# A change to a kernel

A Trainium2 kernel in Tile. Each change is traced through the code before it is run; then its result is given, and at the end why.

## The inputs

From the reference program:

~~~python
kernel_name = 'mk_xattn_ffn_d4_seqx_r8_2e6fd9'
~~~

The reference program's inputs, by name, type and shape:

~~~text
x: float32 [16, 128, 128]
ctx_1024: float32 [16, 128, 128]
mask_BxS2_bk0: bool [16, 128]
L0_xattn_wq: float32 [128, 128]
L0_xattn_bq: float32 [128]
L0_xattn_wk: float32 [128, 128]
L0_xattn_bk: float32 [128]
L0_xattn_wv: float32 [128, 128]
L0_xattn_bv: float32 [128]
L0_xattn_wo: float32 [128, 128]
L0_xattn_bo: float32 [128]
L0_ffn_w_r1: float32 [128, 32]
L0_ffn_b_r1: float32 [32]
L0_ffn_w_r2: float32 [32, 8]
L0_ffn_b_r2: float32 [8]
L0_ffn_w_h1: float32 [128, 32]
L0_ffn_b_h1: float32 [32]
L0_ffn_w_h2: float32 [32, 1]
L0_ffn_b_h2: float32 [1]
L0_ffn_expert_w1: float32 [8, 256, 64]
L0_ffn_expert_b1: float32 [8, 64]
L0_ffn_expert_w2: float32 [8, 64, 384]
L0_ffn_expert_b2: float32 [8, 384]
L0_ffn_w_s1: float32 [256, 64]
L0_ffn_b_s1: float32 [64]
L0_ffn_w_s2: float32 [64, 384]
L0_ffn_b_s2: float32 [384]
L0_ffn_shared_weight: float32 []
L0_ffn_w_f1: float32 [128, 256]
L0_ffn_b_f1: float32 [256]
L0_ffn_w_f2: float32 [256, 128]
L0_ffn_b_f2: float32 [128]
L0_ffn_integration_weight: float32 [128]
L0_ffn_mu: float32 [128]
L1_xattn_Wq: float32 [128, 128]
L1_xattn_bq: float32 [128]
L1_xattn_Wk: float32 [128, 128]
L1_xattn_bk: float32 [128]
L1_xattn_Wv: float32 [128, 128]
L1_xattn_bv: float32 [128]
L1_xattn_Wo: float32 [128, 128]
L1_xattn_bo: float32 [128]
L1_xattn_w1: float32 [64, 3]
L1_xattn_b1: float32 [64]
L1_xattn_w2: float32 [64, 64]
L1_xattn_b2: float32 [64]
L1_xattn_w3: float32 [1, 64]
L1_xattn_b3: float32 [1]
L1_ffn_router_w: float32 [128, 14]
L1_ffn_w1: float32 [14, 128, 256]
L1_ffn_b1: float32 [14, 256]
L1_ffn_w2: float32 [14, 256, 128]
L1_ffn_b2: float32 [14, 128]
L2_xattn_Wq1: float32 [128, 128]
L2_xattn_Wk1: float32 [128, 128]
L2_xattn_Wv1: float32 [128, 128]
L2_xattn_Wq2: float32 [128, 128]
L2_xattn_Wk2: float32 [128, 128]
L2_xattn_Wv2: float32 [128, 128]
L2_xattn_fc1_w: float32 [128, 128]
L2_xattn_fc1_b: float32 [128]
L2_xattn_fc2_w: float32 [128, 128]
L2_xattn_fc2_b: float32 [128]
L2_xattn_ln1_g: float32 [128]
L2_xattn_ln1_b: float32 [128]
L2_xattn_ln2_g: float32 [128]
L2_xattn_ln2_b: float32 [128]
L2_xattn_ln3_g: float32 [128]
L2_xattn_ln3_b: float32 [128]
L2_ffn_w_q: float32 [2048, 128]
L2_ffn_keys: float32 [8, 32, 2, 128]
L2_ffn_expert_down: float32 [1024, 128]
L2_ffn_expert_up: float32 [1024, 128]
L2_ffn_norm_w: float32 [128]
L3_xattn_Wq: float32 [128, 128]
L3_xattn_Wk: float32 [128, 128]
L3_xattn_Wv: float32 [128, 128]
L3_xattn_Wo: float32 [128, 128]
L3_xattn_bo: float32 [128]
L3_ffn_weight: float32 [128, 128]
L3_ffn_gate_w: float32 [8, 128]
L3_ffn_lora_U: float32 [8, 16, 128]
L3_ffn_lora_V: float32 [8, 128, 16]
~~~

## The kernel

This version passes the check below. Parts that the changes do not touch are left out, as marked.

~~~python
import math
from contextlib import ExitStack, nullcontext
import numpy as np
import concourse.bass as bass
import concourse.tile as tile
from concourse import mybir
from concourse._compat import with_exitstack
F32 = mybir.dt.float32
BF16 = mybir.dt.bfloat16
U8 = mybir.dt.uint8
U32 = mybir.dt.uint32
I32 = mybir.dt.int32
AF = mybir.ActivationFunctionType
ALU = mybir.AluOpType
AX = mybir.AxisListType
P = 128
NB = 16
GB = 4
NG = NB // GB
GT = GB * P
BIG = 1.0e30
ST = NB // 2
TILES = ST + 13
EW = 514
def _column(b):
    return np.reshape(b, (P, 1))
def _row(v):
    return np.broadcast_to(np.reshape(v, (1, -1)), (P, np.size(v)))
def _tall(a):
    return np.concatenate([a, np.zeros((P - a.shape[0], a.shape[1]), np.float32)])
def _packs(i):
# ... lines 32 to 122 left out
    packs["f2"] = [
# ... lines 124 to 128 left out
        ("sel", -np.concatenate([
            np.repeat(np.eye(32), 32, 1), np.tile(np.eye(32), (1, 32)), np.zeros((64, 1024)),
# ... lines 131 to 146 left out
        at, place = 0, {}
# ... lines 148 to 157 left out
def build(ctx: ExitStack, tc: tile.TileContext, x, ctxt, mask, packs, cols, out):
    nc = tc.nc
    PS = bass.MemoryType.PSUM
    const = ctx.enter_context(tc.tile_pool(name="const", bufs=1))
    weights = ctx.enter_context(tc.tile_pool(name="weights", bufs=1))
    dram = ctx.enter_context(tc.tile_pool(name="dram", bufs=1, space=bass.MemoryType.DRAM))
    small = ctx.enter_context(tc.tile_pool(name="small", bufs=4))
    psm = ctx.enter_context(tc.tile_pool(name="psm", bufs=2, space=PS))
    pss = ctx.enter_context(tc.tile_pool(name="pss", bufs=3, space=PS))
    X = const.tile([P, NB, P], F32, name="X")
    sb = {}
    widest = {k: max(packs[name].shape[1] for name in packs if name[0] == k) for k in "af"}
    def load(name):
        n = packs[name].shape[1]
        if name == "c":
            t = const.tile([P, n], F32, name="consts")
        else:
            t = weights.tile([P, widest[name[0]]], F32, name=f"weights_{name[0]}")
        nc.sync.dma_start(t[:, :n], packs[name])
        for key, (n, c, w) in cols[name].items():
            sb[f"{name}.{key}"] = t[:n, c : c + w]
    load("c")
    mask_sb = const.tile([P, NB * P], U8, name="mask_sb")
    mk = const.tile([P, NB], U8, name="mk")
    for n in range(NG):
        gb = slice(n * GB, (n + 1) * GB)
        nc.scalar.dma_start(X[:, gb, :], x.rearrange("b s d -> s b d")[:, gb, :])
        if n == 0:
            nc.scalar.dma_start(mask_sb, mask.rearrange("b s -> (b s)").partition_broadcast(P))
# ... lines 187 to 189 left out
    identb = const.tile([P, P], BF16, name="identb")
    nc.vector.tensor_copy(identb, ident)
    minus_half = const.tile([P, GB], F32, name="minus_half")
    nc.gpsimd.memset(minus_half, -0.5)
    def ps1(name):
        return psm.tile([P, 512], F32, tag="m", name=name)
    def ps2(name):
        return pss.tile([P, 2, 512], F32, tag="s", name=name)
    def mm(o, lhsT, rhs, start=True, stop=True):
        return nc.tensor.matmul(o, lhsT=lhsT, rhs=rhs, start=start, stop=stop)
    def rsqrt(o, v, eps, factor=None):
        w = v.shape[-1]
        ve = small.tile([P, w], F32, tag="rs_v")
        if factor is None:
            nc.vector.tensor_scalar_add(ve, v, eps)
        else:
            nc.vector.tensor_scalar(ve, v, factor, eps, ALU.mult, ALU.add)
        nc.gpsimd.tensor_tensor(o, ve, minus_half[:, :w], ALU.pow)
    def moments(xin, eps=1e-5, factor=None):
        st = small.tile([P, GB, 6], F32, tag="ln_st")
        mv = small.tile([P, GB, 2], F32, tag="ln_mv")
        for b in range(GB):
            nc.vector.bn_stats(st[:, b, :], xin[:, b, :])
            nc.vector.bn_aggr(mv[:, b, :], st[:, b, :])
        rstd = small.tile([P, GB], F32, tag="ln_rstd")
        rsqrt(rstd, mv[:, :, 1], eps, factor)
        return mv, rstd
    def layernorm(o, xin, eps=1e-5, factor=None):
        mv, rstd = moments(xin, eps, factor)
        for b in range(GB):
            last = nc.vector.tensor_scalar(
                o[:, b, :], xin[:, b, :], mv[:, b, 0:1], rstd[:, b : b + 1], ALU.subtract, ALU.mult
            )
        return last
    def transposed(o, xin, copy=None):
        pt = ps1("pt")
        for b in range(GB):
            nc.tensor.transpose(pt[:, b * P : (b + 1) * P], xin[:, b, :], ident)
        (copy or nc.scalar.copy)(o, pt)
    ctxT = const.tile([P, NB * P], F32, name="ctxT")
    arrivals = ExitStack()
    ctx_pool = arrivals.enter_context(tc.tile_pool(name="ctx", bufs=1, side="right"))
    ctx_sb = []
    for n in range(NG):
        t = ctx_pool.tile([P, GB, P], F32, name=f"ctx_sb{n}")
# ... lines 235 to 238 left out
    def grp(n):
        return slice(n * GB, (n + 1) * GB), slice(n * GT, (n + 1) * GT)
    nmss = []
    for j in range(2):
        nm = const.tile([P, 4, 4, 32], BF16, name=f"nms{j}")
        nc.gpsimd.memset(nm, 0.0)
        nmss.append(nm)
    parts = const.tile([P, 4, P], BF16, name="parts")
    ones = const.tile([P, P], BF16, name="ones")
    nc.gpsimd.memset(ones, 1.0)
    for b in range(GB):
        nc.vector.tensor_scalar_mul(parts[:, b], ones, sb["c.parts"][:, b : b + 1])
    issue = mybir.DependencyInfo(mybir.DependencyClass.NoSync, mybir.DependencyReason.DATA)
    def heads_attention(pk, scale, keep=None, cmask=None, cmaskT=None, warm=False, arrive=None,
                        finished=None, between=None):
        w = {k: sb[f"{pk}.{k}"] for k in cols[pk]}
        before = 6
        ahead = 11 if warm else 5
        alive = (ahead + 3) // GB + 1
        spread = before + 1 if warm else 3
        chain = []
        with tc.tile_pool(name=f"at_{pk}", bufs=2) as wk:
            if "qb" in w:
                qb = wk.tile([P, 1], F32, name="qb_s", bufs=1)
                nc.vector.tensor_scalar_mul(qb, w["qb"], scale)
            Vs = []
            for j in range(2):
                v = wk.tile([P, GB, 4, 160], F32, name=f"V{j}", bufs=1)
                nc.gpsimd.memset(v.rearrange("p b r x -> p (b r x)"), 0.0)
                Vs.append(v)
            group = {}
            def mmo(*args, **kw):
                ins = mm(*args, **kw).ins
                if chain:
                    tc.add_manual_dep(ins, chain[-1].name, issue, reason="order")
                chain.append(ins)
            def begin_norm(n):
                if arrive:
                    arrive(n, group[n - 1]["last"].ins if n else None)
                gb, _ = grp(n)
                xn = wk.tile([P, GB, P], F32, name="xn", bufs=1)
                with tc.issue_after(group[n - 1]["last"].ins) if n else nullcontext():
                    last = layernorm(xn, X[:, gb, :])
                nc.gpsimd.tensor_add(
                    X[:, gb, :], X[:, gb, :], w["bo"].unsqueeze(1).to_broadcast([P, GB, P])
                )
                group[n] = {"xn": xn, "nm": wk.tile([P, GB, 16], F32, name="nm", bufs=alive)}
                pk = ps1("pk")
                mm(pk, w["wk"], ctxT[:, grp(n)[1]])
                K = wk.tile([P, GT], F32, name="K", bufs=alive)
                with nullcontext() if n else tc.issue_after(last.ins):
                    if keep is not None:
                        nc.vector.scalar_tensor_tensor(
                            K, pk, w["kb"], mask_sb[:, grp(n)[1]], ALU.add, ALU.mult
# ... lines 293 to 297 left out
                    Kb = wk.tile([P, 4, GT], F32, name="Kb", bufs=1)
# ... lines 299 to 301 left out
            def begin_turn(n):
                xT = wk.tile([P, GT], F32, name="xT", bufs=1)
                transposed(xT, group[n]["xn"])
                group[n]["xT"] = xT
            def begin_queries(n):
# ... lines 307 to 309 left out
                Q = wk.tile([P, GT], F32, name="Q")
# ... lines 311 to 315 left out
                if warm:
                    for k, t in (("sq", Q), ("sk", d["K"])):
                        d[k] = wk.tile([P, GB], F32, name=f"t_{k}", bufs=alive)
# ... lines 319 to 321 left out
            def begin_blocks(n):
                Qb = wk.tile([P, 4, GT], F32, name="Qb", bufs=(spread + 3) // GB + 1)
                for g in range(4):
                    nc.scalar.activation(
                        Qb[:, g, :], group[n]["Q"], AF.Identity, scale=sb["c.gmask"][:, g : g + 1]
                    )
                group[n]["Qb"] = Qb
            def begin_values(n):
                V = Vs[n % 2]
# ... lines 331 to 344 left out
                group[n]["oT"] = wk.tile([P, GT], F32, name="oT")
# ... lines 346 to 369 left out
            def split(n, nm):
# ... lines 371 to 373 left out
                rest = wk.tile([P, GB, 4, 4], F32, name="rest", bufs=1)
# ... lines 375 to 382 left out
            def turn(n):
                pm = psm.tile([P, 1024], BF16, tag="m", name="pm")
                for g in range(4):
                    nc.tensor.transpose(
                        pm[:, g * P : (g + 1) * P],
                        nmss[n % 2][:, g].rearrange("p r j -> p (r j)"), identb,
                    )
                rows = wk.tile([P, 4, P], BF16, name="rows")
                nc.scalar.copy(rows.rearrange("p g q -> p (g q)"), pm[:, :512])
                group[n]["rows"] = rows
# ... lines 393 to 408 left out
            def over_keys(o, left, pTs):
                for g in range(4):
                    for r in range(4):
                        mmo(o[32 * r : 32 * r + 32], left(r, g),
                            pTs[r // 2][:, r % 2, g * P : (g + 1) * P], start=g == 0, stop=g == 3)
            def block_of_ones(r, g):
                return sb["c.sums"][:, 32 * g : 32 * g + 32]
            def inverse(s):
                y = wk.tile([P, P], F32, name="inv")
                nc.vector.reciprocal(y, s)
                return y
            def squared(i):
                Es = []
                for st in shifted(i):
                    E = wk.tile([P, 2, 512], F32, name="pT", bufs=6)
                    nc.scalar.activation(E, st, AF.Exp, scale=8.0**-0.5)
                    E2 = wk.tile([P, 2, 512], F32, name="E2", bufs=2)
                    nc.gpsimd.tensor_mul(E2, E, E)
                    Es.append((E, E2))
                return zip(*Es)
            def measured(i, Es, E2s):
                n, b = divmod(i, GB)
                if b == 0:
                    group[n]["var"] = wk.tile([P, GB], F32, name="t_var")
# ... lines 433 to 441 left out
            def apply_temperatures(n):
# ... lines 443 to 448 left out
                F = wk.tile([P, 3, 16, GB], F32, name="t_F", bufs=1)
# ... lines 450 to 458 left out
                h1 = wk.tile([64, 64], F32, name="t_h1", bufs=1)
# ... lines 460 to 462 left out
                h2 = wk.tile([64, 64], F32, name="t_h2", bufs=1)
# ... lines 464 to 466 left out
                c = wk.tile([P, 16, GB], F32, name="t_c", bufs=1)
# ... lines 468 to 473 left out
                own = wk.tile([P, 16, GB], F32, name="t_own", bufs=1)
                nc.vector.tensor_mul(own, c, hm)
                c2 = small.tile([P, GB], F32, tag="t_c2")
# ... lines 477 to 480 left out
            def exponents(i):
                pTs = []
                for st in shifted(i):
                    pT = wk.tile([P, 2, 512], F32, name="pT", bufs=6 if warm else 4)
                    if keep is not None:
                        nc.scalar.activation(pT, st, AF.Exp, bias=keep[1][:, i : i + 1])
                    else:
                        nc.scalar.activation(pT, st, AF.Exp)
                    pTs.append(pT)
                return pTs
            def weighted(i, pTs):
                n, b = divmod(i, GB)
                V, oT = Vs[n % 2], group[n]["oT"]
                av = ps1("av").rearrange("p (k q) -> p k q", k=4)
                over_keys(av[:, 0], lambda r, g: V[:, b, r, 32 * g : 32 * g + 32], pTs)
                over_keys(av[:, 1], block_of_ones, pTs)
                nc.vector.tensor_mul(oT[:, b * P : (b + 1) * P], av[:, 0], inverse(av[:, 1]))
                if warm and b == GB - 1:
                    lo = wk.tile([P, GT], F32, name="xT", bufs=1)
                    nc.vector.tensor_scalar_min(lo, oT, 0.0)
                    nc.vector.scalar_tensor_tensor(oT, oT, 0.0, lo, ALU.max, ALU.add)
            def finish(n):
                gb, _ = grp(n)
                oT = group.pop(n)["oT"]
                po = ps1("po")
                for b in range(GB):
                    mm(po[:, b * P : (b + 1) * P], oT[:, b * P : (b + 1) * P], w["wo"])
                nc.vector.tensor_add(X[:, gb, :], X[:, gb, :], po.rearrange("p (b d) -> p b d", b=GB))
            def due(at, of=GB):
                n, b = divmod(at, of)
                return n if b == 0 and 0 <= n < NG else None
# ... lines 512 to 542 left out
    def layer0_attention():
        w = {k: sb[f"a0.{k}"] for k in cols["a0"]}
        with tc.tile_pool(name="mask", bufs=1) as pool:
            pen = pool.tile([P, NB * P], BF16, name="pen")
            out = pool.tile([P, NB], F32, name="keys_out")
            def arrive(n, last):
                gt = grp(n)[1]
                transposed(ctxT[:, gt], ctx_sb[n])
                nc.scalar.activation(
                    pen[:, gt], mask_sb[:, gt], AF.Identity, bias=w["pen"][:, 1:2],
                    scale=w["pen"][:, 0:1],
                )
                if n == 1:
                    with tc.issue_after(last):
                        nc.vector.tensor_scalar(out, mk, 1.0e5, -1.0e5, ALU.mult, ALU.add)
            heads_attention("a0", 8.0**-0.5, keep=(pen, out), arrive=arrive)
        arrivals.close()
    def layer0_ffn():
        w = {k: sb[f"f0.{k}"] for k in cols["f0"]}
        HT = GT // 2
        with tc.tile_pool(name="f0w", bufs=2) as wk:
            sw = wk.tile([P, 2], F32, name="sw", bufs=1)
# ... lines 565 to 567 left out
            half = wk.tile([P, 2], F32, name="half", bufs=1)
            nc.vector.tensor_scalar_mul(half[:, 0:1], w["iw"], 0.5)
            nc.vector.tensor_scalar_mul(half[:, 1:2], w["b_h2"], 0.5)
            mid = wk.tile([P, 1], F32, name="mid", bufs=1)
            nc.gpsimd.memset(mid, 0.5)
            selm = wk.tile([P, 4 * P], BF16, name="selm", bufs=1)
            nc.vector.tensor_copy(selm, w["selm"])
            eb2 = wk.tile([P, 384], BF16, name="eb2", bufs=1)
# ... lines 576 to 582 left out
            for j in range(2):
                Ts.append(wk.tile([P, 2, GB, 4, 32], F32, name=f"T{j}", bufs=1))
                nc.gpsimd.memset(Ts[j].rearrange("p k b t e -> p (k b t e)"), 0.0)
                T32s.append(wk.tile([P, 2, GT], F32, name=f"T32{j}", bufs=1))
                T16s.append(wk.tile([P, 2, GT], BF16, name=f"T16{j}", bufs=1))
                hss.append(wk.tile([P, HT], F32, name=f"hs{j}", bufs=1))
                hhs.append(wk.tile([P, HT], F32, name=f"hh{j}", bufs=1))
# ... lines 590 to 592 left out
                Ws.append(wk.tile([P, 3, GT], F32, name=f"W{j}", bufs=1))
                nc.vector.tensor_copy(Ws[j][:, 2, :], sw[:, 0:1].to_broadcast([P, GT]))
            group = {}
            def routing(n):
                gb, _ = grp(n)
                xn = wk.tile([P, GB, P], F32, name="xn", bufs=1)
                layernorm(xn, X[:, gb, :])
                yield
                I = wk.tile([P, GT], F32, name="I0")
# ... lines 602 to 605 left out
                hr = wk.tile([32, GT], F32, name="hr", bufs=1)
# ... lines 607 to 611 left out
                L = wk.tile([P, GB, 8], F32, name="L")
# ... lines 613 to 618 left out
                gt = wk.tile(sh, F32, name="gt", bufs=1)
                eq = wk.tile(sh, F32, name="eq", bufs=1)
# ... lines 621 to 627 left out
                rank = wk.tile([P, GB, 8], F32, name="rank")
                nc.vector.tensor_reduce(rank, gt, AX.X, ALU.add)
                top = wk.tile([P, GB], F32, name="top")
                nc.vector.tensor_reduce(top, L, AX.X, ALU.max)
                E = wk.tile([P, GB, 8], F32, name="E")
                nc.vector.tensor_sub(E, L, top.unsqueeze(2).to_broadcast([P, GB, 8]))
                nc.scalar.activation(E, E, AF.Exp)
                T = Ts[n % 2]
# ... lines 636 to 641 left out
                own = wk.tile([P, GB, 8], F32, name="own")
                nc.vector.tensor_add(own, T[:, 0, :, 3, :8], T[:, 1, :, 3, :8])
                den = wk.tile([P, GB], F32, name="den")
# ... lines 645 to 661 left out
                M = wk.tile([P, 2, 4, GT], BF16, name="M")
# ... lines 663 to 675 left out
            def step(j, I, v, T16, M, W):
# ... lines 677 to 682 left out
                hm = wk.tile([P, 2, 4, HT], F32, name="hm")
                for c in range(0, 4, 2):
# ... lines 685 to 690 left out
                    he = wk.tile([P, 2, HT], F32, name="he")
# ... lines 692 to 697 left out
                def control(part):
                    ds_ = slice(part * P, (part + 1) * P)
                    pc = ps2("pc").rearrange("p r (k t) -> p (r k) t", k=2)
                    mm(pc[:, 2, :], w["ws2"][:, ds_], hs)
                    for c in range(4):
                        at = c * 384 + part * P
                        mm(pc[:, :2, :], w["ew2"][:, at : at + P], hm[:, :, c, :], start=c == 0,
                           stop=False)
                    mm(pc[:, :2, :], eb2[:, ds_], T16, start=False)
                    return pc[:, :3, :]
                def three(name):
                    return wk.tile([P, 3, HT], F32, name=name)
                def thrice(t):
                    return t.unsqueeze(1).to_broadcast([P, 3, HT])
                err = wk.tile([P, HT], F32, name="err")
# ... lines 713 to 730 left out
                vn = wk.tile([P, HT], F32, name="vn", bufs=4)
# ... lines 732 to 736 left out
                u = wk.tile([P, HT], F32, name="u")
                nc.vector.tensor_add(u, g[:, 0, :], g[:, 1, :])
                nc.vector.tensor_add(u, u, g[:, 2, :])
                xn = wk.tile([P, HT], F32, name="xnext")
# ... lines 741 to 745 left out
                hf = wk.tile([P, 2, HT], F32, name="hf")
# ... lines 747 to 754 left out
                halt = wk.tile([P, HT], F32, name="halt")
# ... lines 756 to 759 left out
                refined = wk.tile([P, HT], F32, name="refined")
# ... lines 761 to 764 left out
                In = wk.tile([P, HT], F32, name="In", bufs=4)
# ... lines 766 to 798 left out
    tables = [
        {k: dram.tile([TILES * P, P], F32, name=f"{k}{j}") for k in ("rows", "outs")}
        for j in range(2)
    ]
    zero = const.tile([P, P], F32, name="zero")
    nc.gpsimd.memset(zero, 0.0)
    def clear_tables():
        for d in tables:
            nc.sync.dma_start(
                d["rows"].rearrange("(t p) d -> p t d", p=P),
                zero.unsqueeze(1).to_broadcast([P, TILES, P]),
            )
    def layer1_ffn(wk):
        w = {k: sb[f"f1.{k}"] for k in cols["f1"]}
        earlier = wk.tile([P, P], BF16, name="earlier", bufs=1)
        nc.vector.tensor_copy(earlier, w["earlier"])
        state = []
        for j in range(2):
            d = dict(tables[j])
            d["xn"] = wk.tile([P, ST, P], F32, name="xn", bufs=1)
            d["H"] = wk.tile([P, ST, 14], BF16, name="H")
            d["S"] = wk.tile([P, ST + 1, 14], BF16, name="S")
            nc.vector.memset(d["S"][:, 0, :], 0.0)
            d["prob"] = wk.tile([P, ST], F32, name="prob")
            state.append(d)
        def routing(n):
# ... lines 825 to 830 left out
            xT = wk.tile([P, GT], F32, name="xT", bufs=1)
# ... lines 832 to 837 left out
            L = wk.tile(sh, F32, name="L")
            nc.vector.tensor_copy(L, pl.rearrange("p (b e) -> p b e", b=GB))
            top = small.tile([P, GB], F32, tag="top")
            nc.vector.tensor_reduce(top, L, AX.X, ALU.max)
            nc.vector.tensor_sub(L, L, top.unsqueeze(2).to_broadcast(sh))
            lead = wk.tile(sh, F32, name="lead")
            nc.vector.tensor_single_scalar(lead, L, 0.0, ALU.is_equal)
            nc.vector.tensor_mul(lead, lead, w["at"].unsqueeze(1).to_broadcast(sh))
            first = small.tile([P, GB], F32, tag="first")
# ... lines 847 to 854 left out
        def places(k):
            d = state[k]
            H, S = d["H"], d["S"]
            N = ST * 14
# ... lines 859 to 862 left out
            full = wk.tile([P, 14, ST], F32, name="full", bufs=1)
# ... lines 864 to 867 left out
            count = small.tile([P, 14], F32, tag="count")
            nc.vector.tensor_reduce(count, full, AX.X, ALU.add)
            below = wk.tile([P, 14, 14], F32, name="below", bufs=1)
# ... lines 871 to 874 left out
            at = small.tile([P, 14], F32, tag="at")
            nc.vector.tensor_reduce(at, below, AX.X, ALU.add)
            sh = [P, ST, 14]
            row = wk.tile(sh, F32, name="row", bufs=1)
# ... lines 879 to 883 left out
            pos = wk.tile([P, ST], F32, name="pos")
            nc.vector.tensor_reduce(pos, row, AX.X, ALU.add)
            place = wk.tile([P, ST], U32, name="place")
# ... lines 887 to 898 left out
            upto = wk.tile([1, TILES, 14], F32, name="upto", bufs=1)
# ... lines 900 to 903 left out
            ex = wk.tile([1, TILES], F32, name="ex")
            nc.vector.tensor_reduce(ex, upto, AX.X, ALU.add)
            where = wk.tile([1, TILES], I32, name="where")
# ... lines 907 to 909 left out
        def biases(k):
            d = state[k]
            H = d["H"]
            for m in range(2):
# ... lines 914 to 917 left out
                HT = wk.tile([P, GT], F32, name="xT", bufs=1)[:14]
# ... lines 919 to 925 left out
        def add(i, p, y):
            nc.vector.scalar_tensor_tensor(X[:, i, :], y, p, X[:, i, :], ALU.mult, ALU.add)
        def tiles(k):
# ... lines 929 to 933 left out
            for t in range(0, TILES, 3):
                of = wk.tile([P, 3, P], F32, name="of", bufs=3)
# ... lines 936 to 942 left out
                for r in range(3):
                    wt = wk.tile([P, EW], F32, name="wt", bufs=3)
# ... lines 945 to 949 left out
                rT = wk.tile([P, 3 * P], F32, name="rT", bufs=3)
                nc.scalar.copy(rT, pt[:, : 3 * P])
                ph = ps2("ph").rearrange("p u (c x) -> p (u c) x", c=2)
                hs = [wk.tile([P, 2, P], F32, name="h", bufs=4) for _ in range(3)]
# ... lines 954 to 967 left out
                y = wk.tile([P, 3 * P], F32, name="rT", bufs=3)
# ... lines 969 to 971 left out
        def back(k):
            d = state[k]
            gs = [wk.tile([P, GB, P], F32, name="g", bufs=2) for _ in range(2)]
# ... lines 975 to 985 left out
    def layer2_attention(wk):
        w = {k: sb[f"a2.{k}"] for k in cols["a2"]}
        scale = 8.0**-0.5
        sh = [P, GB, P]
        causal_mask = wk.tile(sh, BF16, name="causal_mask", bufs=1)
        nc.vector.tensor_copy(causal_mask, sb["c.causal"].unsqueeze(1).to_broadcast(sh))
        causal_mask = causal_mask.rearrange("p b k -> p (b k)")
        nought = wk.tile([P, 1], BF16, name="nought", bufs=1)
        nc.vector.memset(nought, 0.0)
        shift = wk.tile([P, 1], F32, name="shift", bufs=1)
# ... lines 996 to 999 left out
        A = wk.tile([P, 2, P], F32, name="A", bufs=1)
        nc.scalar.copy(A.rearrange("p k d -> p (k d)"), pw[:, : 2 * P])
        def tokens(tag, bufs):
            return wk.tile(sh, F32, name=tag, bufs=bufs)
        def features(tag, bufs):
            return wk.tile([P, GT], F32, name=tag, bufs=bufs)
        def projected(o, pp, weight, right):
            mm(pp, weight, right)
            nc.scalar.copy(o, pp)
            return o
        def values(o, pp, left, weight):
            for b in range(GB):
                bs = slice(b * P, (b + 1) * P)
                mm(pp[:, bs], left[:, bs], weight)
            nc.scalar.copy(o, pp)
            return o
        def summed(left, right, more):
            pz = ps1("pz")
            for b in range(GB):
                bs = slice(b * P, (b + 1) * P)
                mm(pz[:, bs], left[:, bs], right(bs), stop=False)
                nc.tensor.matmul(
                    pz[:, bs], lhsT=more[:, bs], rhs=ident, start=False, stop=True, is_transpose=True
                )
            return pz.rearrange("p (b d) -> p b d", b=GB)
        def weights(qT, kT, causal):
            pe = ps2("pe")
            e, few = pe[:, 0, :], pe[:, 1, : 2 * GB]
            for b in range(GB):
                mm(few[:, b : b + 1], kT[:, b * P : (b + 1) * P], qT[:, b * P : b * P + 1])
            yield
            mm(e, identb, causal_mask if causal else nought.to_broadcast([P, GT]), stop=False)
            for b in range(GB):
                bs = slice(b * P, (b + 1) * P)
                mm(e[:, bs], qT[:, bs], kT[:, bs], start=False, stop=False)
            seen = small.tile([P, GB], BF16, tag="seen")
# ... lines 1036 to 1039 left out
            gone = small.tile([P, GB], BF16, tag="gone")
            nc.vector.tensor_scalar(gone, few[:, GB:], w["key"], -BIG, ALU.is_le, ALU.mult)
            yield
            for b in range(GB):
# ... lines 1044 to 1047 left out
            top = small.tile([P, GB], F32, tag="top")
            nc.vector.tensor_reduce(top, e.rearrange("p (b k) -> p b k", b=GB), AX.X, ALU.max)
            nc.vector.tensor_scalar(top, top, -0.1 * BIG, -scale, ALU.max, ALU.mult)
            yield
            E = tokens("E", 3)
            total = small.tile([P, GB], F32, tag="total")
            for b in range(GB):
                nc.scalar.activation(
                    E[:, b, :], e[:, b * P : (b + 1) * P], AF.Exp, bias=top[:, b : b + 1], scale=scale,
                    accum_out=total[:, b : b + 1],
                )
            yield
            nc.vector.reciprocal(total, total)
            for b in range(GB):
                nc.scalar.mul(E[:, b, :], E[:, b, :], total[:, b : b + 1])
            yield
            return E
        def turned(E):
            pT = features("T", 9)
            transposed(pT, E)
            return pT
        def centred(r):
            mv, rstd = moments(r)
            yield
            low = small.tile([P, GB], F32, tag="low")
            nc.vector.scalar_tensor_tensor(low, mv[:, :, 0], -1.0, rstd, ALU.mult, ALU.mult)
            x = tokens("x", 4)
            for b in range(GB):
                nc.scalar.activation(
                    x[:, b, :], r[:, b, :], AF.Identity, bias=low[:, b : b + 1],
                    scale=rstd[:, b : b + 1],
                )
            return x
        def normed(x, *kinds):
            pt = ps1("pt")
            for b in range(GB):
                nc.tensor.transpose(pt[:, b * P : (b + 1) * P], x[:, b, :], ident)
            outs = []
            for gain, b in kinds:
                xT = features("T", 9)
                nc.scalar.activation(xT, pt, AF.Identity, bias=b, scale=gain)
                outs.append(xT)
            return outs
        context = {}
        def prepare(n):
            cT = ctxT[:, grp(n)[1]]
            k2 = projected(features("k2", 4), ps1("pk2"), A[:, 1, :], cT)
            yield
            context[n] = k2, values(features("v2", 4), ps1("pv2"), cT, w["Wv2"])
            yield
        def chain(n):
            gb, _ = grp(n)
            mv, rstd = moments(X[:, gb, :])
            yield
            x = tokens("x", 4)
            for b in range(GB):
                nc.vector.tensor_scalar(
                    x[:, b, :], X[:, n * GB + b, :], mv[:, b, 0:1], rstd[:, b : b + 1],
                    ALU.subtract, ALU.mult,
                )
            nc.gpsimd.tensor_add(X[:, gb, :], X[:, gb, :], w["ln3_b"].unsqueeze(1).to_broadcast(sh))
            yield
            xT = features("T", 9)
            transposed(xT, x)
            yield
            q = projected(features("q", 2), ps1("pq"), A[:, 0, :], xT)
            yield
            v = values(features("v", 2), ps1("pv"), xT, w["Wv1"])
            E = yield from weights(q, xT, True)
            pT = turned(E)
            yield
            r = summed(pT, lambda bs: v[:, bs], xT)
            yield
            x = yield from centred(r)
            yield
            xT, = normed(x, (w["ln1_gT"], w["ln1_bT"]))
            yield
            k2, v2 = context[n]
            E = yield from weights(xT, k2, False)
            pT = turned(E)
            yield
            r = summed(pT, lambda bs: v2[:, bs], xT)
            yield
            x = yield from centred(r)
            yield
            xT, more = normed(x, (w["ln2_gT"], w["ln2_bT"]), (w["ln2_gT"], shift))
            yield
            pp = ps1("pp")
            mm(pp, w["fc1_w"], xT)
            h = features("T", 9)
            nc.scalar.activation(h, pp, AF.Relu, bias=w["fc1_bT"])
            yield
            r = summed(h, lambda bs: w["fc2_w"], more)
            yield
            mv, rstd = moments(r)
            for b in range(GB):
                nc.vector.scalar_tensor_tensor(
                    r[:, b, :], r[:, b, :], mv[:, b, 0:1], w["ln3_g"], ALU.subtract, ALU.mult
                )
            yield
            for b in range(GB):
                at = X[:, n * GB + b, :]
                nc.vector.scalar_tensor_tensor(
                    at, r[:, b, :], rstd[:, b : b + 1], at, ALU.mult, ALU.add
                )
            yield
        return prepare, chain
    def layer2_ffn(wk):
        w = {k: sb[f"f2.{k}"] for k in cols["f2"]}
        none = wk.tile([P, 512], BF16, name="none", bufs=1)
        nc.gpsimd.memset(none, 0.0)
        whole = wk.tile([P, P], F32, name="whole", bufs=1)
        nc.gpsimd.memset(whole, 0.0)
        pk = ps1("pk")
        for c in range(16):
            mm(pk[:, c * 32 : (c + 1) * 32], w["w_q"][:, c * P : (c + 1) * P],
               w["keys"][:, c * 32 : (c + 1) * 32])
        keys = wk.tile([P, 512], F32, name="keys", bufs=1)
        nc.vector.tensor_copy(keys, pk)
        nc.vector.tensor_reduce(
            whole[:, :64], keys.rearrange("p (h k) -> p k h", h=8), AX.X, ALU.add
        )
        group = {}
        def begin(n):
            gb, _ = grp(n)
            xn = wk.tile([P, GB, P], F32, name="xn", bufs=1)
            layernorm(xn, X[:, gb, :], 1e-6 * 1e-5, 1.0 + 1e-6)
            xT = wk.tile([P, GT], F32, name="xT")
            transposed(xT, xn, lambda o, i: nc.scalar.mul(o, i, w["norm_w"]))
            pt = ps1("pt")
            mm(pt, whole, xT)
            tT = wk.tile([P, GT], F32, name="tT")
            nc.scalar.copy(tT, pt)
            group[n] = xT, tT
        def gelus(i):
            n, b = divmod(i, GB)
            pg = ps2("pg")
            for c in range(8):
                mm(pg[:, c // 4, c % 4 * P : (c % 4 + 1) * P], w["down"][:, c * P : (c + 1) * P],
                   group[n][0][:, b * P : (b + 1) * P])
            G = wk.tile([P, 8, P], F32, name="G")
            nc.scalar.activation(G, pg.rearrange("p r (c t) -> p (r c) t", c=4), AF.Gelu)
            return G
        def similar(i):
            n, b = divmod(i, GB)
            psim = ps1("psim")
            mm(psim, group[n][0][:, b * P : (b + 1) * P], keys)
            sim = wk.tile([P, 8, 2, 32], F32, name="sim", bufs=3)
            nc.scalar.copy(sim.rearrange("p h s k -> p (h s k)"), psim)
            return sim
        def thresholds(sim):
            best = wk.tile([P, 8, 2, 8], F32, name="best")
            for h in range(8):
                for s_ in range(2):
                    nc.vector.max(best[:, h, s_, :], sim[:, h, s_, :])
                if h % 2:
                    yield
            sums = wk.tile([P, 8, 8, 8], F32, name="sums", bufs=1)
            sh = [P, 8, 8, 8]
            nc.gpsimd.tensor_add(
                sums, best[:, :, 0, :].unsqueeze(3).to_broadcast(sh),
                best[:, :, 1, :].unsqueeze(2).to_broadcast(sh),
            )
            yield
            m8 = wk.tile([P, 8, 8], F32, name="m8")
            for h in range(8):
                nc.vector.max(m8[:, h, :], sums[:, h].rearrange("p a b -> p (a b)"))
                if h in (3, 6):
                    yield
            out = wk.tile([P, 8, 8], F32, name="out")
            nc.scalar.activation(out, m8, AF.Relu)
            yield out
        def grid(sim, h):
            C = wk.tile([P, 32, 32], F32, name="C", bufs=9)
            sh = [P, 32, 32]
            nc.gpsimd.tensor_add(
                C, sim[:, h, 0, :].unsqueeze(2).to_broadcast(sh),
                sim[:, h, 1, :].unsqueeze(1).to_broadcast(sh),
            )
            return C
        def opened(i):
            n, b = divmod(i, GB)
            tT = group[n][1][:, b * P : (b + 1) * P]
            pc = ps2("pc")
            for r in range(2):
                mm(pc[:, r, :], none[:, :P], none, start=True, stop=False)
            for k in range(8):
                mm(pc[:, k // 4, k % 4 * P : (k % 4 + 1) * P], w["sel"][:, k * P : (k + 1) * P], tT,
                   start=False, stop=False)
            return pc
        def taken(pc, h, C, m8):
            at = C.rearrange("p i j -> p (i j)")
            nc.vector.match_replace(at, m8[:, h, :], at, 0.0)
            for k in range(8):
                nc.tensor.matmul(
                    pc[:, k // 4, k % 4 * P : (k % 4 + 1) * P],
                    lhsT=C[:, 4 * k : 4 * k + 4, :].rearrange("p i j -> p (i j)"), rhs=ident,
                    start=False, stop=h == 7 and k % 4 == 3, is_transpose=True,
                )
        def weighted(pc, G):
            nc.vector.scalar_tensor_tensor(
                G, pc.rearrange("p r (c t) -> p (r c) t", c=4), -1.0, G, ALU.mult, ALU.mult
            )
            return G
        def summed(i, A):
            po = ps1("po")[:, :P]
            for c in range(8):
                mm(po, A[:, c, :], w["up"][:, c * P : (c + 1) * P], start=c == 0, stop=c == 7)
            nc.vector.tensor_add(X[:, i, :], X[:, i, :], po)
# ... lines 1257 to 1259 left out
        for at in range(4):
# ... lines 1261 to 1263 left out
        for i in range(NB):
# ... lines 1265 to 1269 left out
            for h in range(8):
# ... lines 1271 to 1273 left out
                taken(pc, h, Cs.pop(8 * i + h), m8)
                if h == 2 and last is not None:
                    summed(i - 1, last)
                if h == 4:
                    G = gelus(i)
# ... lines 1279 to 1285 left out
    def layers_1_and_2():
        waiting = []
        def step():
            if waiting and next(waiting[0], waiting) is waiting:
                del waiting[0]
        def one(part):
            return next(part, waiting) is not waiting
        def together(*parts):
            parts = list(parts)
            while parts:
                parts = [part for part in parts if one(part)]
                yield
        def after(*parts):
            for part in parts:
                yield from part
        def pairs(part):
            while one(part):
                one(part)
                yield
        with ExitStack() as left:
            with tc.tile_pool(name="f1w", bufs=2, side="right") as wf:
# ... lines 1307 to 1309 left out
                def finished(n):
                    if n < NG - 1:
                        waiting.append(routing(n))
                    if n == 1:
                        waiting.append(places(0))
                    if n == 2:
                        waiting.append(first)
                heads_attention("a1", 1.0, warm=True, finished=finished, between=step)
                load("a2")
                waiting[:] = [part for part in waiting if part is not first]
                for part in waiting:
                    for _ in part:
                        pass
                for _ in together(first, after(routing(NG - 1), places(1), biases(0))):
                    pass
                prepare, attention = layer2_attention(
                    left.enter_context(tc.tile_pool(name="a2w", bufs=2))
                )
                contexts = [prepare(n) for n in range(NG)]
                half = together(
                    attention(0), attention(1), after(*contexts)
                )
                second, others = tiles(1), back(0)
                one(second)
                one(others)
                for _ in together(second, after(others, pairs(half)), biases(1)):
                    pass
                load("f2")
# ... lines 1338 to 1343 left out
            with tc.tile_pool(name="f2w", bufs=2, side="right") as wk:
# ... lines 1345 to 1348 left out
                chains = after(attention(2), attention(3))
                for _ in forward:
                    if chains and not one(chains):
                        chains = None
                        load("a3")
    def layer3_attention():
        with tc.tile_pool(name="causal", bufs=1) as pool:
            masks = []
            for k in ("causal", "causalT"):
                m = pool.tile([P, 4, P], BF16, name=f"m_{k}")
                nc.vector.tensor_copy(m, sb[f"c.{k}"].unsqueeze(1).to_broadcast([P, 4, P]))
                masks.append(m.rearrange("p g k -> p (g k)"))
            heads_attention("a3", 8.0**-0.5, cmask=masks[0], cmaskT=masks[1])
    def layer3_ffn():
        w = {k: sb[f"f3.{k}"] for k in cols["f3"]}
        with tc.tile_pool(name="f3w", bufs=2) as wk:
            for n in range(NG):
                gb, _ = grp(n)
                xn = wk.tile([P, GB, P], F32, name="xn")
                layernorm(xn, X[:, gb, :])
                xT = wk.tile([P, GT], F32, name="xT")
                transposed(xT, xn)
                pg, pt = ps1("pg")[:, : GB * 8], ps2("pt")[:, 0, :]
                for b in range(GB):
# ... lines 1373 to 1377 left out
                top = small.tile([P, GB], F32, tag="top")
                nc.vector.tensor_reduce(top, g3, AX.X, ALU.max)
                gate = wk.tile(sh, F32, name="gate")
                nc.vector.tensor_sub(gate, g3, top.unsqueeze(2).to_broadcast(sh))
                nc.scalar.activation(gate, gate, AF.Exp)
                total = small.tile([P, GB], F32, tag="total")
                nc.vector.tensor_reduce(total, gate, AX.X, ALU.add)
                nc.vector.tensor_scalar_mul(total, total, 16.0)
                nc.vector.reciprocal(total, total)
                nc.vector.tensor_mul(gate, gate, total.unsqueeze(2).to_broadcast(sh))
                tg = wk.tile([P, GB, P], F32, name="tg")
# ... lines 1389 to 1393 left out
                tT = wk.tile([P, GT], F32, name="tT")
                transposed(tT, tg)
                po = ps2("po")[:, 0, :]
                for b in range(GB):
                    bs = slice(b * P, (b + 1) * P)
                    mm(po[:, bs], xT[:, bs], w["weight"], start=True, stop=False)
                    mm(po[:, bs], tT[:, bs], w["V"], start=False, stop=True)
                nc.vector.tensor_add(X[:, gb, :], X[:, gb, :], po.rearrange("p (b d) -> p b d", b=GB))
                nc.sync.dma_start(out.rearrange("b s d -> s b d")[:, gb, :], X[:, gb, :])
    for phase, following in (
        (layer0_attention, "f0"), (layer0_ffn, "a1"), (layers_1_and_2, "f1"),
# ... lines 1405 to 1410 left out
def kernel(**inputs):
    import concourse.bacc as bacc
    from concourse.bass_utils import run_bass_kernel_spmd
    cols, packed = _columns(_packs(inputs))
    arrays = {
# ... lines 1416 to 1421 left out
    ap = {
        k: nc.dram_tensor(k, a.shape, mybir.dt.from_np(a.dtype), kind="ExternalInput").ap()
        for k, a in arrays.items()
    }
    out = nc.dram_tensor("out", (NB, P, P), F32, kind="ExternalOutput").ap()
# ... lines 1427 to 1433 left out
~~~

## The check

Each version is built for the chip and then run in the instruction-level simulator with its race detector on. The run must end, and the outputs must be finite and agree with the reference within bounds. A version can fail by a data race, a semaphore race, a deadlock, NaN or inf, wrong values, a read of memory that it has not written, or a refusal by the build. The simulator fills memory that was never written with NaN and refuses most reads of bytes that still belong to an earlier tile. Tile gives a tile its slot at its first write; tiles of one tag take their slots in the order in which the code first writes them, while other ready work may be reordered; a deadlock over slots is found when the kernel is built.

## Change 1, to the kernel above

~~~diff
--- before.py
+++ after.py
@@ -197,23 +197,44 @@
         return pss.tile([P, 2, 512], F32, tag="s", name=name)
     def mm(o, lhsT, rhs, start=True, stop=True):
         return nc.tensor.matmul(o, lhsT=lhsT, rhs=rhs, start=start, stop=stop)
-    def rsqrt(o, v, eps, factor=None):
+    def rsqrt(o, v, eps, factor=None, aside=None):
         w = v.shape[-1]
         ve = small.tile([P, w], F32, tag="rs_v")
-        if factor is None:
+        if aside is not None:
+            nc.scalar.activation(ve, v, AF.Identity, bias=aside, scale=1.0 if factor is None else factor)
+        elif factor is None:
             nc.vector.tensor_scalar_add(ve, v, eps)
         else:
             nc.vector.tensor_scalar(ve, v, factor, eps, ALU.mult, ALU.add)
         nc.gpsimd.tensor_tensor(o, ve, minus_half[:, :w], ALU.pow)
-    def moments(xin, eps=1e-5, factor=None):
+    def moments(xin, eps=1e-5, factor=None, aside=None):
         st = small.tile([P, GB, 6], F32, tag="ln_st")
         mv = small.tile([P, GB, 2], F32, tag="ln_mv")
         for b in range(GB):
             nc.vector.bn_stats(st[:, b, :], xin[:, b, :])
             nc.vector.bn_aggr(mv[:, b, :], st[:, b, :])
         rstd = small.tile([P, GB], F32, tag="ln_rstd")
-        rsqrt(rstd, mv[:, :, 1], eps, factor)
+        rsqrt(rstd, mv[:, :, 1], eps, factor, aside)
         return mv, rstd
+    def columns(v):
+        t = const.tile([P, 1], F32, name="eps")
+        nc.gpsimd.memset(t, v)
+        return t
+    def scaled(o, xin, mv, rstd, aside):
+        low = small.tile([P, GB], F32, tag="low")
+        if aside:
+            minus = small.tile([P, GB], F32, tag="minus")
+            nc.scalar.mul(minus, mv[:, :, 0], -1.0)
+            for b in range(GB):
+                nc.scalar.mul(low[:, b : b + 1], minus[:, b : b + 1], rstd[:, b : b + 1])
+        else:
+            nc.vector.scalar_tensor_tensor(low, mv[:, :, 0], -1.0, rstd, ALU.mult, ALU.mult)
+        for b in range(GB):
+            nc.scalar.activation(
+                o[:, b, :], xin[:, b, :], AF.Identity, bias=low[:, b : b + 1],
+                scale=rstd[:, b : b + 1],
+            )
+        return o
     def layernorm(o, xin, eps=1e-5, factor=None):
         mv, rstd = moments(xin, eps, factor)
         for b in range(GB):
@@ -1046,8 +1067,9 @@
                    stop=b == GB - 1)
             yield
             top = small.tile([P, GB], F32, tag="top")
-            nc.vector.tensor_reduce(top, e.rearrange("p (b k) -> p b k", b=GB), AX.X, ALU.max)
-            nc.vector.tensor_scalar(top, top, -0.1 * BIG, -scale, ALU.max, ALU.mult)
+            most = pe[:, 1, 2 * GB : 3 * GB]
+            nc.vector.tensor_reduce(most, e.rearrange("p (b k) -> p b k", b=GB), AX.X, ALU.max)
+            nc.vector.tensor_scalar(top, most, -0.1 * BIG, -scale, ALU.max, ALU.mult)
             yield
             E = tokens("E", 3)
             total = small.tile([P, GB], F32, tag="total")
@@ -1066,18 +1088,10 @@
             pT = features("T", 9)
             transposed(pT, E)
             return pT
-        def centred(r):
-            mv, rstd = moments(r)
-            yield
-            low = small.tile([P, GB], F32, tag="low")
-            nc.vector.scalar_tensor_tensor(low, mv[:, :, 0], -1.0, rstd, ALU.mult, ALU.mult)
-            x = tokens("x", 4)
-            for b in range(GB):
-                nc.scalar.activation(
-                    x[:, b, :], r[:, b, :], AF.Identity, bias=low[:, b : b + 1],
-                    scale=rstd[:, b : b + 1],
-                )
-            return x
+        def centred(r, aside):
+            mv, rstd = moments(r, aside=aside)
+            yield
+            return scaled(tokens("x", 4), r, mv, rstd, aside is not None)
         def normed(x, *kinds):
             pt = ps1("pt")
             for b in range(GB):
@@ -1095,16 +1109,11 @@
             yield
             context[n] = k2, values(features("v2", 4), ps1("pv2"), cT, w["Wv2"])
             yield
-        def chain(n):
+        def chain(n, aside=None):
             gb, _ = grp(n)
-            mv, rstd = moments(X[:, gb, :])
-            yield
-            x = tokens("x", 4)
-            for b in range(GB):
-                nc.vector.tensor_scalar(
-                    x[:, b, :], X[:, n * GB + b, :], mv[:, b, 0:1], rstd[:, b : b + 1],
-                    ALU.subtract, ALU.mult,
-                )
+            mv, rstd = moments(X[:, gb, :], aside=aside)
+            yield
+            x = scaled(tokens("x", 4), X[:, gb, :], mv, rstd, aside is not None)
             nc.gpsimd.tensor_add(X[:, gb, :], X[:, gb, :], w["ln3_b"].unsqueeze(1).to_broadcast(sh))
             yield
             xT = features("T", 9)
@@ -1118,7 +1127,7 @@
             yield
             r = summed(pT, lambda bs: v[:, bs], xT)
             yield
-            x = yield from centred(r)
+            x = yield from centred(r, aside)
             yield
             xT, = normed(x, (w["ln1_gT"], w["ln1_bT"]))
             yield
@@ -1128,7 +1137,7 @@
             yield
             r = summed(pT, lambda bs: v2[:, bs], xT)
             yield
-            x = yield from centred(r)
+            x = yield from centred(r, aside)
             yield
             xT, more = normed(x, (w["ln2_gT"], w["ln2_bT"]), (w["ln2_gT"], shift))
             yield
@@ -1139,7 +1148,7 @@
             yield
             r = summed(h, lambda bs: w["fc2_w"], more)
             yield
-            mv, rstd = moments(r)
+            mv, rstd = moments(r, aside=aside)
             for b in range(GB):
                 nc.vector.scalar_tensor_tensor(
                     r[:, b, :], r[:, b, :], mv[:, b, 0:1], w["ln3_g"], ALU.subtract, ALU.mult
@@ -1154,6 +1163,7 @@
         return prepare, chain
     def layer2_ffn(wk):
         w = {k: sb[f"f2.{k}"] for k in cols["f2"]}
+        eps = columns(1e-6 * 1e-5)
         none = wk.tile([P, 512], BF16, name="none", bufs=1)
         nc.gpsimd.memset(none, 0.0)
         whole = wk.tile([P, P], F32, name="whole", bufs=1)
@@ -1171,7 +1181,7 @@
         def begin(n):
             gb, _ = grp(n)
             xn = wk.tile([P, GB, P], F32, name="xn", bufs=1)
-            layernorm(xn, X[:, gb, :], 1e-6 * 1e-5, 1.0 + 1e-6)
+            scaled(xn, X[:, gb, :], *moments(X[:, gb, :], None, 1.0 + 1e-6, eps), True)
             xT = wk.tile([P, GT], F32, name="xT")
             transposed(xT, xn, lambda o, i: nc.scalar.mul(o, i, w["norm_w"]))
             pt = ps1("pt")
@@ -1285,6 +1295,7 @@
         summed(NB - 1, last)
     def layers_1_and_2():
         waiting = []
+        eps = columns(1e-5)
         def step():
             if waiting and next(waiting[0], waiting) is waiting:
                 del waiting[0]
@@ -1346,7 +1357,7 @@
                 one(forward)
                 for _ in half:
                     pass
-                chains = after(attention(2), attention(3))
+                chains = after(attention(2, eps), attention(3, eps))
                 for _ in forward:
                     if chains and not one(chains):
                         chains = None
~~~

### Trace

1. The hunks in order.
 - `rsqrt` and `moments` gain `aside`. With it, `ve` (tag "rs_v" of `small`, 4 slots) is written by a ScalarE Identity with a [P,1] bias.
 - New `columns(v)`: `const.tile([P, 1], F32, name="eps")` plus a GpSimd memset.
 - New `scaled`: tags "low" and "minus" of `small`, then four ScalarE activations.
 - `weights`: the row maximum goes to `pe[:, 1, 8:12]` in PSUM before it is scaled into `top`.
 - `centred` and `chain` use `scaled` and pass `aside` on.
 - `layer2_ffn` makes `eps = columns(1e-6 * 1e-5)`, and `begin` uses it.
 - `layers_1_and_2` makes `eps = columns(1e-5)` and passes it to `attention(2, eps)` and `attention(3, eps)`.

2. `rsqrt`: the old result is v·factor + eps. The new one is Identity(scale·v + bias), the same sum. For an absent `factor` the scale is 1.0. The Trainium skill on ScalarE gives `func(scale * in + bias)` with a per-partition bias operand, so `aside` of [P,1] is legal. `v` is `mv[:, :, 1]`, width GB = 4, in SBUF. In `begin`, `eps` is passed as `None`, and the `aside` branch is tested first, so `None` is never used in arithmetic.

3. `scaled`: `low` is −mean·rstd on both branches. With `aside`, `minus` is written whole, and each of four columns of `low` is written before being read as a bias. x·rstd − mean·rstd equals (x − mean)·rstd up to rounding. In `chain`, `xin` is `X[:, gb, :]` and the loop indexes b = 0..3 within the group, matching the old `n * GB + b`. The following GpSimd add into `X` is written after those reads, so Tile tracks it as a write after read.

4. `most`: `pe` is [P, 2, 512] F32, so row 1 is a second bank. `few` takes columns 0..7, and `most` takes 8..11, with no overlap. VectorE may write 4-byte data to PSUM, and `e` is the one PSUM tensor input of the reduce. The next instruction reads `most` from PSUM and writes `top` in SBUF. `top` is now first written by the second instruction, still before `E` reads it as bias. Lines of `weights` are left out, but the printed ones name only columns of `few` in that row. Values are unchanged.

5. `columns` is called twice. Do the two tiles share a slot? The pool is `tc.tile_pool(name="const", bufs=1)`, and both calls use name "eps" and the same variable `t`. In this code the name acts as tag: `nm = const.tile(..., name=f"nms{j}")` makes two live tiles in the same pool from one variable, kept apart only by name, and `lo` is written under name "xT" to reuse that slot. Whether the key is the name or the variable, both `eps` tiles get one tag, with one slot. So the memset of the second `eps` must wait until the first is released, and release depends on every access to the first.

6. Which accesses does the first `eps` have? It is memset to 1e-5 at the head of `layers_1_and_2`. Its reads are only in `chains = after(attention(2, eps), attention(3, eps))`, because `attention(0)` and `attention(1)` have `aside` None. Each chain reads it in four `moments` calls: at its start, in two `centred` calls, and before the final output. The last read is thus near the end of chain 3.

7. Where is the second `eps` written and read? `columns(1e-6 * 1e-5)` is near the head of `layer2_ffn`, so it is executed by the first `one(forward)`, printed before `chains` is built. The memset is therefore second in the tag, and waits for the reads of step 6. Its readers are the `rsqrt` calls in `begin(0)` to `begin(3)`.

8. Can the chains finish without the second `eps`, so that the wait merely delays? Take `begin(0)`. `similar`, `gelus` and `opened` for i = 0 index `group[0]`, so `begin(0)` is traced early in `forward`. The exact call is in left-out lines. The chains advance at most one step per step of `forward`, and a chain has over twenty yields, while chain 3 starts only after chain 2 ends.
 - `begin(0)` writes `ve` under "rs_v" by `nc.scalar.activation(ve, v, AF.Identity, bias=aside, ...)`, which needs the second `eps`.
 - It then makes `pt` under tag "m", a first write that needs `xn`, which needs that `rstd`.
 - Later tiles of "rs_v" and "m" in the chains are first written after these, because tiles of one tag take their slots in code order.
 - Chain reads of the first `eps` traced after `begin(0)` each write a later "rs_v" tile, so they cannot run before the `ve` of `begin(0)`.

9. This closes a cycle: the memset of `eps` 2 waits for the release of `eps` 1; the release waits for the chains' `rsqrt` reads; those wait for their turn at "rs_v" and "m" behind `begin(0)`; `begin(0)` waits for the memset. More slots in `small` do not matter, since the order of first writes holds.

10. Does the cycle need the unseen position of `begin(0)`? Suppose `begin(0)` came late enough for chain 2's first reads to precede it. `begin(2)` reads `X` of group 2, which chain 2 updates, and chain 3 has four more reads of `eps` 1. For no cycle, all eight reads would have to be traced before any `begin`. But `for _ in forward` interleaves the chains with sixteen iterations that already need `group[0]`. Nor can the reads be treated as reads of an overwritten value: Tile holds the release for all accessors, so no wrong eps is read.

11. Other places: `eps` 1 is memset long before its use, both [P,1] tiles are small, and operands are in SBUF for GpSimd. No further fault shows.

12. Ranking: the arithmetic and PSUM hunks hold. The single-slot tag "eps" in `const`, with two overlapping lifetimes, gives a certain slot cycle, found as the kernel is built and before any value could be read. The forecast is a deadlock.

Verdict before the run: it deadlocks (chance of passing: 4 in 100).

### Result

The version deadlocked.

~~~text
DeadlockException: Deadlock detected!
Tile eps_7332 (needed by I-7333, InstMemset from kernel.py::221) is waiting for a slot of tag 'eps' (without tag= or offset=, a tile's tag is its name) of pool 'const' (bufs=1); all of that tag's slots are held by eps_3283.
Tile weights_a_9343 (needed by I-9344, InstDMACopy from kernel.py::176) is waiting for a slot of tag 'weights_a' (without tag= or offset=, a tile's tag is its name) of pool 'weights' (bufs=1); all of that tag's slots are held by weights_a_6152.
Tile weights_f_10482 (needed by I-10483, InstDMACopy from kernel.py::176) is waiting for a slot of tag 'weights_f' (without tag= or offset=, a tile's tag is its name) of pool 'weights' (bufs=1); all of that tag's slots are held by weights_f_7292.
If the tiles on a line above must be live at the same time, raise bufs= for their tag or give some of them another tag.
  line 1438, in kernel: with tile.TileContext(nc) as tc:
~~~

## Trying a fix

Step 5 of the trace found this fault, and steps 6 to 9 its cycle: eps_7332, written by memset I-7333, is the tile of columns(1e-6 * 1e-5), and eps_3283, holding the one slot of tag 'eps' in 'const', is that of columns(1e-5). The two need separate names.

~~~diff
--- before.py
+++ after.py
@@ -217,6 +217,6 @@
         rsqrt(rstd, mv[:, :, 1], eps, factor, aside)
         return mv, rstd
-    def columns(v):
-        t = const.tile([P, 1], F32, name="eps")
+    def columns(v, name):
+        t = const.tile([P, 1], F32, name=name)
         nc.gpsimd.memset(t, v)
         return t
@@ -1164,5 +1164,5 @@
     def layer2_ffn(wk):
         w = {k: sb[f"f2.{k}"] for k in cols["f2"]}
-        eps = columns(1e-6 * 1e-5)
+        eps = columns(1e-6 * 1e-5, "eps_rms")
         none = wk.tile([P, 512], BF16, name="none", bufs=1)
         nc.gpsimd.memset(none, 0.0)
@@ -1296,5 +1296,5 @@
     def layers_1_and_2():
         waiting = []
-        eps = columns(1e-5)
+        eps = columns(1e-5, "eps_ln")
         def step():
             if waiting and next(waiting[0], waiting) is waiting:
~~~

Each name is its own tag with one slot and is written once, so neither memset waits for a release. The weights lines of the message likely follow from the stalled chains and feed-forward. The new cost is one more [P,1] tile in 'const', padded to 32 bytes per partition, so a tight SBUF total could overflow. A second fault in the order of the tags "minus", "low" or "rs_v", or small value differences through 1e-11 and the mean product, could still show. Chance of passing: 82 in 100.

The patched version passed the check.

The pass confirms that the shared tag caused the deadlock; nothing is shown of a chip, where the patched version was not run. The patch cures the fault for the check: both constants stay live together, no order is added and no part of the change is given up. Its price is one more [P,1] tile in `const`. That the weight waits followed from the stalled work was a guess, and the pass bears it out.

## Why change 1 failed

The rule that decides the case is in the message: a tile without `tag=` or `offset=` takes its name as its tag, so in a pool with `bufs=1`, where the calls give no `bufs=` of their own, one name means one slot only, however many calls ask for it.

Before the change these lines had no constant tile to share. `rsqrt`, which `moments` calls, passed `eps` as an immediate to `tensor_scalar_add` or `tensor_scalar`, so there was no `eps` tile in `const` to wait for.

On a chip. The build stops while the instructions are being ordered, so no program exists and nothing reaches a chip.

The trace in hindsight. Steps 5 to 9 decided it: one name, one slot, overlapping lifetimes, and a memset waiting on readers behind it. The message confirms the slot pair and the tag rule that step 5 inferred from `nms{j}` and `xT`.

Step 10 is false in "sixteen iterations that already need `group[0]`": with `n, b = divmod(i, GB)` only iterations 0 to 3 index `group[0]`, and the later ones index `group[1]` to `group[3]`. The first iteration alone carries its argument.

Step 7's "executed by the first `one(forward)`" and step 8's position of `begin(0)` rested on left-out lines. The edge through "rs_v" in steps 8 and 9 is not named by the message, and the run does not test it alone. The trace did not foresee the waits on the weight tiles. The patched version keeps the arithmetic and PSUM changes of steps 2 to 4 and passed, so together they stay within the check's bounds.

To carry over. When a helper that allocates from a `bufs=1` pool under a fixed name, with no `bufs=` of its own, is called more than once, check whether any reader of the earlier tile must wait, directly or through the order of another tag's first writes, for work that needs the later tile. If so, the build deadlocks: give the two tiles different names or tags, or raise `bufs` for their tag. A reader that waits for nothing of the kind only delays the later tile.
